# A change to a kernel

A Trainium2 kernel in raw Bass. Each change is traced through the code before it is run; then its result is given, and at the end why.

## The inputs

From the reference program:

~~~python
kernel_name = 'mk_vit_tower_cls_d2_tok_img768_r4_66144b'
~~~

The reference program's inputs, by name, type and shape:

~~~text
x: float32 [32, 3, 64, 64]
cls_tok: float32 [1, 1, 192]
L0_tok_W: float32 [192, 768]
L0_tok_b: float32 [192]
L0_attn_w_qkv: float32 [192, 576]
L0_attn_b_qkv: float32 [576]
L0_attn_w_l: float32 [12, 12]
L0_attn_b_l: float32 [12]
L0_attn_w_w: float32 [12, 12]
L0_attn_b_w: float32 [12]
L0_attn_w_proj: float32 [192, 192]
L0_attn_b_proj: float32 [192]
L0_ffn_norm_scale: float32 [192]
L0_ffn_gate_w: float32 [16, 192]
L0_ffn_gate_b: float32 [16]
L0_ffn_mlp1_w: float32 [16, 768, 192]
L0_ffn_mlp1_b: float32 [16, 768]
L0_ffn_mlp2_w: float32 [16, 192, 384]
L0_ffn_mlp2_b: float32 [16, 192]
L1_attn_Wb: float32 [192, 192]
L1_attn_bb: float32 [192]
L1_attn_Wd: float32 [192, 1]
L1_attn_bd: float32 [1]
L1_attn_Wi: float32 [192, 192]
L1_attn_bi: float32 [192]
L1_attn_gamma: float32 [192]
L1_attn_beta: float32 [192]
L1_ffn_router_w: float32 [192, 8]
L1_ffn_wi: float32 [8, 192, 768]
L1_ffn_wo: float32 [8, 768, 192]
~~~

## The kernel

This version passes the check below. Parts that the changes do not touch are left out, as marked.

~~~python
from contextlib import ExitStack
import concourse.bass as bass
from concourse import mybir
F32 = mybir.dt.float32
F32R = mybir.dt.float32r
ALU = mybir.AluOpType
ACT = mybir.ActivationFunctionType
AX_X = mybir.AxisListType.X
IMAGES, PATCHES, DIM = 32, 16, 192
SEQ = PATCHES + 1
TOKENS = IMAGES * SEQ
IMG_TILE = 7
TILE = IMG_TILE * SEQ
NTILES = -(-IMAGES // IMG_TILE)
TILE_IMGS = [min(IMG_TILE, IMAGES - IMG_TILE * i) for i in range(NTILES)]
ROWS = [n * SEQ for n in TILE_IMGS]
HALF = TOKENS // 2
KA, KB = 128, DIM - 128
PIX = 768
PIXC = PIX // 128
HEADS, HDIM = 12, 16
HG = HEADS // 2
HROWS = HG * SEQ
E0, F0, TOPK = 16, 384, 4
E1, F1 = 8, 768
C0, C1 = F0 // 128, F1 // 128
W1C = 768
W2C0, W2C1 = C0 * DIM, C1 * DIM
NBLK = DIM // 3
LIMIT = 7.0
EPS = 1e-5
PI = 3.14159265358979
TWO_PI_HI = 6.28125
TWO_PI_LO = 2 * PI - TWO_PI_HI
MAGIC = 12582912.0
def layout(blocks):
    at, out = 0, {}
    for name, n in blocks:
        out[name] = (at, n)
        at += n
    return out, at
# ... lines 42 to 44 left out
PK2, PK2_COLS = layout([
    ("scale", DIM), ("gate_a", E0), ("gate_b", E0), ("gb", E0), ("b1", E0 * 6),
    ("wall_a", 7 * NBLK), ("wall_b", 7 * NBLK), ("ball", 7), ("gamma", DIM), ("beta", DIM),
    ("sel", NBLK), ("rout_a", E1), ("rout_b", E1)])
RW, RW_COLS = layout([
    ("ones", 128), ("bv", DIM), ("bw", HEADS * SEQ), ("b2", DIM)])
def build(nc, xp, tokw, rows, pk1, pk2, w0, w1, out):
    ctx = ExitStack()
    with ctx:
        def sb(name, shape, dt=F32, stack=ctx):
            return stack.enter_context(nc.sbuf_tensor(name, shape, dt))
        def sem(name):
            return ctx.enter_context(nc.semaphore(name))
# ... lines 58 to 68 left out
        ssq = sb("ssq", [128, NTILES])
        gl = sb("gl", [128, NTILES, E0])
        gmax = sb("gmax", [128, NTILES])
        gsum = sb("gsum", [128, NTILES])
        grec = sb("grec", [128, NTILES])
        gexp = sb("gexp", [128, NTILES, E0])
        top8 = sb("top8", [128, NTILES, 8])
        above = sb("above", [128, NTILES, E0])
        equal = sb("equal", [128, NTILES, E0])
        same = [sb(f"same{k}", [128, NTILES, E0]) for k in range(2)]
        count = sb("count", [128, NTILES])
        comb = sb("comb", [128, NTILES, E0])
        eps_t = sb("eps_t", [128, 1])
        hpi_t = sb("hpi_t", [128, 1])
        eps_col, half_pi_col = eps_t[:, 0:1], hpi_t[:, 0:1]
        comb_t = sb("comb_t", [16, NTILES, 128])
        b1x = sb("b1x", [128, E0 * 6])
        xa_hi = sb("xa_hi", [128, TOKENS], F32R)
        xa_lo = sb("xa_lo", [128, TOKENS], F32R)
# ... lines 88 to 130 left out
        hid_hi = [sb(f"hid_hi{k}", [128, C1, TOKENS], F32R) for k in range(2)]
        hid_lo = [sb(f"hid_lo{k}", [128, C1, TOKENS], F32R) for k in range(2)]
        w2_hi = [sb(f"w2_hi{k}", [128, W2C1], F32R) for k in range(2)]
        w2_lo = [sb(f"w2_lo{k}", [128, W2C1], F32R) for k in range(2)]
        lin = sb("lin", [128, C0, TOKENS])
        glu = sb("glu", [128, C0, TOKENS])
        gact = sb("gact", [128, C0, TOKENS])
        aval = sb("aval", [128, C0, TOKENS])
        ps = ctx.enter_context(nc.psum_tensor("ps", [128, 8, 512], F32))
        def p1(name, r=128):
            a, n = PK1[name]
            return pk1_sb[0:r, a:a + n]
        def p2(name, r=128):
            a, n = PK2[name]
            return pk2_sb[0:r, a:a + n]
        def rw(name, r=1):
            a, n = RW[name]
            return rows_sb[0:r, a:a + n]
        def tile_cols(i):
            return slice(TILE * i, TILE * i + ROWS[i])
# ... lines 151 to 171 left out
        moe = [dict(raw1=[sem(f"m{k}_raw1_{j}") for j in range(2)], raw2=[sem(f"m{k}_raw2_{j}") for j in range(2)],
                    **{n: sem(f"m{k}_{n}") for n in ("w1_hi", "w1_lo", "w2_hi", "w2_lo", "up", "glu", "lin", "clamp",
                                                     "gact", "aval", "hid_hi", "hid_lo", "down", "y")})
               for k in range(2)]
        wall_mm, bvec_ready, dec_ready, inj_ready = (sem(n) for n in ("wall_mm", "bvec_ready", "dec_ready", "inj_ready"))
# ... lines 177 to 181 left out
        DOWN_BANKS = (0, 1, 2, 6, 7)
        LAYERS = [
            dict(E=E0, C=C0, W2=W2C0, dram=w0, s=moe[0]),
            dict(E=E1, C=C1, W2=W2C1, dram=w1, s=moe[1]),
        ]
        def periods(eng, n_experts, period):
            period(0, 0, 0, 0, True, True)
            period(1, 1, 0, 1, True, True)
            with eng.Fori(0, n_experts // 2 - 2) as i:
                period(2 * i + 2, 0, i + 1, 2, True, True)
                period(2 * i + 3, 1, i + 1, 2, True, True)
            period(n_experts - 2, 0, n_experts // 2 - 1, 2, True, False)
            period(n_experts - 1, 1, n_experts // 2 - 1, 2, True, False)
            period(n_experts, 0, n_experts // 2, 2, False, False)
        block = ctx.enter_context(nc.Block())
        @block.sync
        def _(sp):
# ... lines 199 to 204 left out
            def load1(layer, dram, e, k):
                sp.dma_start(raw1[k][:], dram[bass.ds(e, 1), :, 0:2 * W1C].rearrange("a p c -> (a p) c"))\
                  .then_inc(layer["s"]["raw1"][k], 16)
            def load2(layer, dram, e, k):
                n = layer["W2"]
                sp.dma_start(raw2[k][:, 0:n], dram[bass.ds(e, 1), :, 2 * W1C:2 * W1C + n].rearrange("a p c -> (a p) c"))\
                  .then_inc(layer["s"]["raw2"][k], 16)
            for n, layer in enumerate(LAYERS):
                s = layer["s"]
                for k in range(2):
                    if n:
                        sp.wait_ge(LAYERS[0]["s"]["w1_hi"], 2 * (E0 - 1 + k))
                        sp.wait_ge(LAYERS[0]["s"]["w1_lo"], 2 * (E0 - 1 + k))
                    load1(layer, layer["dram"], k, k)
                    if n:
                        sp.wait_ge(LAYERS[0]["s"]["w2_hi"], E0 - 1 + k)
                        sp.wait_ge(LAYERS[0]["s"]["w2_lo"], E0 - 1 + k)
                    load2(layer, layer["dram"], k, k)
                with sp.Fori(0, layer["E"] // 2 - 1) as i:
# ... lines 224 to 230 left out
            for i in range(NTILES):
                sp.wait_ge(moe[1]["y"], NTILES * (E1 - 1) + i + 1)
                sp.dma_start(out[tile_cols(i), :], h[0:ROWS[i], i, :]).then_inc(stored, 16)
            sp.wait_ge(stored, 16 * NTILES)
        @block.scalar
        def _(act):
            act.dma_start(ident[:], pk1[:, 0:128]).then_inc(ident_in, 16)
            act.dma_start(pk1_sb[:], pk1).then_inc(pk1_in, 16)
            act.dma_start(pk2_sb[:], pk2).then_inc(pk2_in, 16)
            act.dma_start(wmix[HROWS:HROWS + 1, 0].rearrange("p g n -> p (g n)"),
                          rows[0:1, RW["bw"][0]:RW["bw"][0] + HEADS * SEQ]).then_inc(bw_in, 16)
            def root(k):
                act.wait_ge(ln[k]["mean"], NTILES)
                act.wait_ge(cleared, 8)
                act.activation(sd[:], mv[:, :, 1], ACT.Sqrt, bias=eps_col).then_inc(ln[k]["sd"], 1)
            def evac_transposed(k, b0, n=KB):
                act.wait_ge(tr[k]["mm"], NTILES)
                act.activation(xt[:, 0, 0:4 * TILE].rearrange("p (t c) -> p t c", t=4),
                               ps[:, b0, :].rearrange("p (t c) -> p t c", t=4)[:, :, 0:TILE], ACT.Copy)\
                   .then_inc(tr[k]["act"], 1)
                act.activation(xt[:, 0, 4 * TILE:TOKENS], ps[:, b0 + 2, 0:ROWS[4]], ACT.Copy).then_inc(tr[k]["act"], 1)
                act.activation(xt[0:n, 1, 4 * TILE:TOKENS], ps[0:n, b0 + 2, 128:128 + ROWS[4]], ACT.Copy)\
                   .then_inc(tr[k]["act"], 1)
            def split_x(k, t):
                act.wait_ge(tr[t]["act"], 3)
                act.wait_ge(tr[t]["dve"], 1)
                act.activation(xa_hi[:], xt[:, 0, :], ACT.Copy).then_inc(xhi[k], 1)
                act.activation(xb_hi[:], xt[:, 1, :], ACT.Copy).then_inc(xhi[k], 1)
                act.activation(xb_hl[0:64, :], xt[0:64, 1, :], ACT.Copy).then_inc(xhi[k], 1)
            def split_w1(layer, e, k, pair, reused):
                s = layer["s"]
                act.wait_ge(s["raw1"][k], 16 * pair + 16)
                if reused:
                    act.wait_ge(s["up"], 6 * e - 6)
                for a in (0, W1C):
                    act.activation(w1_hi[k][:, a:a + W1C], raw1[k][:, a:a + W1C], ACT.Copy).then_inc(s["w1_hi"], 1)
            def split_w2(layer, e, k, pair, reused):
                s = layer["s"]
                act.wait_ge(s["raw2"][k], 16 * pair + 16)
                if reused:
                    act.wait_ge(s["down"], NTILES * e - NTILES)
                act.activation(w2_hi[k][:, 0:layer["W2"]], raw2[k][:, 0:layer["W2"]], ACT.Copy).then_inc(s["w2_hi"], 1)
            root(0)
            evac_transposed(0, 5)
            act.wait_ge(pk1_in, 16)
            for c, K in ((0, KA), (1, KB)):
                act.wait_ge(qk_mm, 2 * c + 2)
                act.activation(k_sb[0:K, c, :].rearrange("p (a b) -> p a b", a=2), ps[0:K, 4 * c + 2:4 * c + 4, 0:HALF],
                               ACT.Identity, bias=p1("bqk")[0:K, 2 + c:3 + c]).then_inc(k_ready, 1)
            act.wait_ge(q_ready, 2)
            for g in range(HG):
                act.activation(qg[0:KB, 1, :, g * SEQ:(g + 1) * SEQ], q_sb[0:KB, 1, :].rearrange("p (b n) -> p b n", n=SEQ),
                               ACT.Copy, scale=p1("wl")[0:KB, HEADS + g:HEADS + g + 1]).then_inc(qg_act, 1)
            for i, r in enumerate(ROWS):
                act.wait_ge(v_mm, i + 1)
                act.activation(v_pad[0:r, i].rearrange("p (q o) (k d) -> p q (o k) d", o=2, k=2)[:, :, 0:4:3, :],
                               ps[0:r, i, 0:DIM].rearrange("p (q o d) -> p q o d", o=2, d=HDIM), ACT.Copy).then_inc(v_ready, 1)
            for n in range(5):
                if n < 4:
                    act.wait_ge(sc_mm, n + 1)
                    act.activation(lg[0:HROWS, n, :], ps[0:HROWS, n, 0:HALF], ACT.Identity,
                                   bias=p1("bl")[0:HROWS, n // 2:n // 2 + 1]).then_inc(lg_ready, 1)
                if n:
                    act.wait_ge(lg_shift, n)
                    act.activation(prob[0:HROWS, n - 1, :], lg[0:HROWS, n - 1, :], ACT.Exp).then_inc(exp_ready, 1)
            split_w1(LAYERS[0], 0, 0, 0, False)
            split_w1(LAYERS[0], 1, 1, 0, False)
            evac_transposed(1, 0)
            root(1)
            act.wait_ge(ssq_ready, 2)
            act.activation(sd[:], ssq[:], ACT.Sqrt, bias=eps_col).then_inc(rms_sd, 1)
            evac_transposed(2, 0, 128)
            split_x(0, 2)
            def exps(k, E):
                act.wait_ge(rt[k]["shift"], 1)
                act.activation(gexp[:, :, 0:E], gexp[:, :, 0:E], ACT.Exp).then_inc(rt[k]["exp"], 1)
            def period0(p, k, pair, age, has_up, has_next):
                layer, s = LAYERS[0], moe[0]
                def linear(j):
                    act.wait_ge(s["up"], 6 * p + 2 * j + 2)
                    if age:
                        act.wait_ge(s["aval"], C0 * p - C0 + j + 1)
                    slot = 2 * ((2 * j + 1) % 3)
                    act.activation(lin[:, j, :].rearrange("p (a b) -> p a b", a=2), ps[:, slot:slot + 2, 0:HALF],
                                   ACT.Identity, bias=b1x[:, bass.ds(6 * p + 3 + j, 1)]).then_inc(s["lin"], 1)
                def gated(j):
                    act.wait_ge(s["glu"], C0 * p + j + 1)
                    if age:
                        act.wait_ge(s["aval"], C0 * p - C0 + j + 1)
                    act.activation(gact[:, j, :], glu[:, j, :], ACT.Gelu_apprx_sigmoid).then_inc(s["gact"], 1)
                def high(j, e, b):
                    act.wait_ge(s["aval"], C0 * e + j + 1)
                    if age > 1 and j == 0:
                        act.wait_ge(s["down"], NTILES * p - NTILES)
                    act.activation(hid_hi[b][:, j, :], aval[:, j, :], ACT.Copy).then_inc(s["hid_hi"], 1)
                if age:
                    high(2, p - 1, 1 - k)
                if has_up:
                    linear(0)
                    gated(0)
                    linear(1)
                    high(0, p, k)
                    gated(1)
                    linear(2)
                    gated(2)
                    high(1, p, k)
                if has_next:
                    split_w1(layer, p + 2, k, pair + 1, True)
                if has_up:
                    split_w2(layer, p, k, pair, age > 1)
                if age == 0:
                    exps(0, E0)
                if age == 1:
                    act.wait_ge(ct_mm, NTILES)
                    act.activation(comb_t[:, 0:4, 0:TILE], ps[0:E0, 7, :].rearrange("p (t c) -> p t c", t=4)[:, :, 0:TILE],
                                   ACT.Copy).then_inc(ct_ready, 1)
                    act.activation(comb_t[:, 4, 0:ROWS[4]], ps[0:E0, 6, 0:ROWS[4]], ACT.Copy).then_inc(ct_ready, 1)
            periods(act, E0, period0)
            root(2)
            evac_transposed(3, 5)
            split_w1(LAYERS[1], 0, 0, 0, False)
            split_w1(LAYERS[1], 1, 1, 0, False)
            halves = "p (b t) -> p b t"
            for c in range(3):
                act.wait_ge(wall_mm, c + 1)
                act.activation(bvec[:, c, :], ps[:, c, 0:HALF], ACT.Identity, bias=p2("ball")[:, c:c + 1])\
                   .then_inc(bvec_ready, 1)
            act.wait_ge(wall_mm, 4)
            act.activation(dec[:], ps[:, 6, 0:HALF], ACT.Sigmoid, bias=p2("ball")[:, 6:7]).then_inc(dec_ready, 1)
            act.wait_ge(nsq_ready, 1)
            act.activation(norm[:], norm[:], ACT.Sqrt).then_inc(norm_ready, 1)
            for c in range(3):
                act.wait_ge(wall_mm, 5 + c)
                act.activation(rmat[:, :, c, 3, :].rearrange("p t b -> p b t"),
                               ps[:, 3 + c, 0:HALF].rearrange(halves, t=SEQ), ACT.Identity,
                               bias=p2("ball")[:, 3 + c:4 + c]).then_inc(inj_ready, 1)
            act.wait_ge(ang_ready, 2)
            act.activation(sin_h[:], half_ang[:], ACT.Sin).then_inc(sin_ready, 1)
            act.activation(cos_h[:], habs[:], ACT.Sin, scale=-1.0, bias=half_pi_col).then_inc(sin_ready, 1)
            act.wait_ge(scan_done, 1)
            act.wait_ge(hx_ready, NTILES + 1)
            for c in range(3):
                act.activation(hz[0:64, c, 0:HALF].rearrange(halves, t=SEQ),
                               hs[0:64, :, c, :].rearrange("p t b -> p b t"), ACT.Copy).then_inc(hz_act, 1)
            for i, r in enumerate(ROWS):
                act.wait_ge(ht_mm, i + 1)
                act.activation(xw[0:r, i, :].rearrange("p (b c) -> p c b", c=3),
                               ps[0:r, i, 0:DIM].rearrange("p (c b) -> p c b", c=3), ACT.Copy).then_inc(ht_ready, 1)
            root(3)
            root(4)
            evac_transposed(4, 5, 128)
            split_x(1, 4)
            exps(1, E1)
            def period1(p, k, pair, age, has_up, has_next):
                layer, s = LAYERS[1], moe[1]
                for j in range(C1 if has_up else 0):
                    act.wait_ge(s["up"], 6 * p + j + 1)
                    if j == 0 and age > 1:
                        act.wait_ge(s["down"], NTILES * p - NTILES)
                    slot = 2 * (j % 3)
                    act.activation(hid_hi[k][:, j, :].rearrange("p (a b) -> p a b", a=2), ps[:, slot:slot + 2, 0:HALF],
                                   ACT.Relu).then_inc(s["hid_hi"], 1)
                if has_next:
                    split_w1(layer, p + 2, k, pair + 1, True)
                if has_up:
                    split_w2(layer, p, k, pair, age > 1)
            periods(act, E1, period1)
        @block.gpsimd
        def _(pool):
            pool.memset(eps_t[:], EPS).then_inc(cleared, 1)
            pool.memset(hpi_t[:], PI / 2).then_inc(cleared, 1)
            pool.memset(h[:], 0.0).then_inc(cleared, 1)
            pool.memset(mv[:], 1.0).then_inc(cleared, 1)
            pool.memset(ssq[:], 1.0).then_inc(cleared, 1)
            pool.memset(gl[:], 0.0).then_inc(cleared, 1)
            pool.memset(v_pad[:], 0.0).then_inc(cleared, 1)
            def low_w1(layer, e, k, pair, reused):
                s = layer["s"]
                if reused:
                    pool.wait_ge(s["up"], 6 * e - 6)
                for n, a in enumerate((0, W1C)):
                    pool.wait_ge(s["w1_hi"], 2 * e + n + 1)
                    pool.tensor_tensor(w1_lo[k][:, a:a + W1C], raw1[k][:, a:a + W1C], w1_hi[k][:, a:a + W1C].bitcast(F32),
                                       ALU.subtract).then_inc(s["w1_lo"], 1)
            def low_w2(layer, e, k, pair, reused):
                s, n = layer["s"], layer["W2"]
                if reused:
                    pool.wait_ge(s["down"], NTILES * e - NTILES)
                pool.wait_ge(s["w2_hi"], e + 1)
                pool.tensor_tensor(w2_lo[k][:, 0:n], raw2[k][:, 0:n], w2_hi[k][:, 0:n].bitcast(F32), ALU.subtract)\
                    .then_inc(s["w2_lo"], 1)
            def make_period(layer):
                def period(p, k, pair, age, has_up, has_next):
                    if has_next:
                        low_w1(layer, p + 2, k, pair + 1, True)
                    if has_up:
                        low_w2(layer, p, k, pair, age > 1)
                return period
            pool.wait_ge(pk1_in, 16)
            pool.wait_ge(ln[0]["xn"], NTILES)
            for i, r in enumerate(ROWS):
                pool.tensor_tensor(h[0:r, i, :], h[0:r, i, :], p1("bp", r), ALU.add).then_inc(hb_ready, 1)
            low_w1(LAYERS[0], 0, 0, 0, False)
            low_w1(LAYERS[0], 1, 1, 0, False)
            pool.wait_ge(ln[1]["xn"], NTILES)
            for i, r in enumerate(ROWS):
                pool.tensor_tensor(h[0:r, i, :], h[0:r, i, :], xn[0:r, i, :], ALU.add).then_inc(hx_ready, 1)
            periods(pool, E0, make_period(LAYERS[0]))
            low_w1(LAYERS[1], 0, 0, 0, False)
            low_w1(LAYERS[1], 1, 1, 0, False)
            pool.wait_ge(tr[3]["mm"], NTILES)
            pool.memset(hz[:], 0.0).then_inc(hx_ready, 1)
            pool.wait_ge(ln[2]["xn"], NTILES)
# ... lines 444 to 449 left out
        def _(dve):
# ... lines 451 to 469 left out
            def evac_transposed(k, b0, n=KB):
                dve.wait_ge(tr[k]["mm"], NTILES)
                dve.tensor_copy(xt[0:n, 1, 0:4 * TILE].rearrange("p (t c) -> p t c", t=4),
                                ps[0:n, b0 + 1, :].rearrange("p (t c) -> p t c", t=4)[:, :, 0:TILE]).then_inc(tr[k]["dve"], 1)
            def split_x(k):
                dve.wait_ge(xhi[k], 1)
                dve.tensor_tensor(xa_lo[:], xt[:, 0, :], xa_hi[:].bitcast(F32), ALU.subtract).then_inc(xlo[k], 1)
                dve.wait_ge(xhi[k], 2)
                dve.tensor_tensor(xb_hl[64:128, :], xt[64:128, 1, :], xb_hi[64:128, :].bitcast(F32), ALU.subtract)\
                   .then_inc(xlo[k], 1)
            def route(k, E, top, on_probs):
                s, n = rt[k], [0]
                def step(ins):
                    n[0] += 1
                    ins.then_inc(s["step"], 1)
                    dve.wait_ge(s["step"], n[0])
                g, x, c = gl[:, :, 0:E], gexp[:, :, 0:E], comb[:, :, 0:E]
                over = [128, NTILES, E]
                def each(v):
                    return v.unsqueeze(2).to_broadcast(over)
                def normalize(v):
                    step(dve.tensor_reduce(gsum[:], v, AX_X, ALU.add))
                    step(dve.reciprocal(grec[:], gsum[:]))
                dve.wait_ge(s["mm"], NTILES)
                bank = ps[:, 6, 0:NTILES * E].rearrange("p (t e) -> p t e", e=E)
                for tiles, m in ((slice(0, 4), TILE), (slice(4, 5), ROWS[4])):
                    if k == 0:
                        step(dve.tensor_tensor(gl[0:m, tiles, 0:E], bank[0:m, tiles, :], p2("gb", m).unsqueeze(1)
                                               .to_broadcast([m, tiles.stop - tiles.start, E]), ALU.add))
                    else:
                        step(dve.tensor_copy(gl[0:m, tiles, 0:E], bank[0:m, tiles, :]))
                step(dve.tensor_reduce(gmax[:], g, AX_X, ALU.max))
                dve.tensor_tensor(x, g, each(gmax[:]), ALU.subtract).then_inc(s["shift"], 1)
                key = g
                if on_probs:
                    dve.wait_ge(s["exp"], 1)
                    normalize(x)
                    step(dve.tensor_tensor(x, x, each(grec[:]), ALU.mult))
                    key = x
                for i in range(NTILES):
                    last = dve.max(top8[:, i, :], key[:, i, :])
                    if i < NTILES - 1:
                        last.then_inc(s["step"], 1)
                        n[0] += 1
                step(last)
                bound = top8[:, :, top - 1:top].to_broadcast(over)
                step(dve.tensor_tensor(above[:, :, 0:E], key, bound, ALU.is_gt))
                step(dve.tensor_reduce(count[:], above[:, :, 0:E], AX_X, ALU.add))
                step(dve.tensor_tensor(same[0][:, :, 0:E], key, bound, ALU.is_equal))
                step(dve.tensor_copy(equal[:, :, 0:E], same[0][:, :, 0:E]))
                src, d = 0, 1
                while d < E:
                    a, b = same[src], same[1 - src]
                    dve.tensor_copy(b[:, :, 0:d], a[:, :, 0:d]).then_inc(s["step"], 1)
                    n[0] += 1
                    step(dve.tensor_tensor(b[:, :, d:E], a[:, :, d:E], a[:, :, 0:E - d], ALU.add))
                    src, d = 1 - src, 2 * d
                place = same[src][:, :, 0:E]
                step(dve.tensor_tensor(place, place, each(count[:]), ALU.add))
                step(dve.scalar_tensor_tensor(place, place, float(top), equal[:, :, 0:E], ALU.is_le, ALU.mult))
                step(dve.tensor_tensor(place, place, above[:, :, 0:E], ALU.add))
                if not on_probs:
                    dve.wait_ge(s["exp"], 1)
                last = dve.tensor_tensor(c, place, x, ALU.mult)
                if not on_probs:
                    step(last)
                    normalize(c)
                    last = dve.tensor_tensor(c, c, each(grec[:]), ALU.mult)
                last.then_inc(s["comb"], 1)
# ... lines 539 to 541 left out
                dve.wait_ge(tok_mm, i + 1)
                dve.tensor_tensor(h[0:r, i, :], ps[0:r, i, 0:DIM], tokw_sb[0:r, PIXC, :], ALU.add).then_inc(h0_ready, 1)
            layer_norm(0, h, lambda i: dve.wait_ge(h0_ready, i + 1))
            evac_transposed(0, 5)
            dve.wait_ge(pk1_in, 16)
            delta = p1("delta", HROWS).unsqueeze(1).to_broadcast([HROWS, 2 * HEADS, SEQ])
            dve.tensor_tensor(wmix[0:HROWS].rearrange("p a g n -> p (a g) n"),
                              p1("ww", HROWS).unsqueeze(2).to_broadcast([HROWS, 2 * HEADS, SEQ]), delta, ALU.mult)\
               .then_inc(wmix_ready, 1)
            for c, K in ((0, KA), (1, KB)):
                dve.wait_ge(qk_mm, 2 * c + 1)
                dve.tensor_scalar(q_sb[0:K, c, :].rearrange("p (a b) -> p a b", a=2), ps[0:K, 4 * c:4 * c + 2, 0:HALF],
                                  p1("bqk")[0:K, c:c + 1], HDIM ** -0.5, ALU.add, ALU.mult).then_inc(q_ready, 1)
            dve.wait_ge(q_ready, 2)
            for c, K, g0 in ((0, KA, 0), (0, KA, HG), (1, KB, HG)):
                for g in range(g0, g0 + HG):
                    dve.tensor_scalar(qg[0:K, c, :, g * SEQ:(g + 1) * SEQ], q_sb[0:K, c, :].rearrange("p (b n) -> p b n", n=SEQ),
                                      p1("wl")[0:K, HEADS * c + g:HEADS * c + g + 1], None, ALU.mult).then_inc(qg_dve, 1)
            for n in range(5):
                by = [HROWS, IMAGES // 2, SEQ]
                if n < 4:
                    x = lg[0:HROWS, n, :].rearrange("p (b m) -> p b m", m=SEQ)
                    dve.wait_ge(lg_ready, n + 1)
                    dve.tensor_reduce(smax[0:HROWS, n, :], x, AX_X, ALU.max).then_inc(smax_ready, 1)
                    dve.wait_ge(smax_ready, n + 1)
                    dve.tensor_tensor(x, x, smax[0:HROWS, n, :].unsqueeze(2).to_broadcast(by), ALU.subtract)\
                       .then_inc(lg_shift, 1)
                if n:
                    y = prob[0:HROWS, n - 1, :].rearrange("p (b m) -> p b m", m=SEQ)
                    dve.wait_ge(exp_ready, n)
                    dve.tensor_reduce(ssum[0:HROWS, n - 1, :], y, AX_X, ALU.add).then_inc(ssum_ready, 1)
                    dve.wait_ge(ssum_ready, n)
                    dve.reciprocal(srec[0:HROWS, n - 1, :], ssum[0:HROWS, n - 1, :]).then_inc(srec_ready, 1)
                    dve.wait_ge(srec_ready, n)
                    dve.tensor_tensor(y, y, srec[0:HROWS, n - 1, :].unsqueeze(2).to_broadcast(by), ALU.mult)\
                       .then_inc(prob_ready, 1)
            for i, r in enumerate(ROWS):
                dve.wait_ge(mix_mm, i + 1)
                if i >= 2:
                    dve.wait_ge(tr[1]["mm"], i - 1)
                ni = TILE_IMGS[i]
                by = [r, HEADS, ni, SEQ]
                dve.tensor_tensor(abd[i % 2][0:r, :, 0:r].rearrange("p g (b n) -> p g b n", n=SEQ),
                                  ps[0:r, 4 + i % 2, 0:HEADS * SEQ].rearrange("p (g n) -> p g n", n=SEQ).unsqueeze(2)
                                  .to_broadcast(by),
                                  p1("mask", r)[:, 0:ni].unsqueeze(1).unsqueeze(3).to_broadcast(by), ALU.mult)\
                   .then_inc(abd_ready, 1)
            evac_transposed(1, 0)
            for i, r in enumerate(ROWS):
                dve.wait_ge(proj_mm, i + 1)
                dve.wait_ge(hb_ready, i + 1)
                dve.tensor_tensor(h[0:r, i, :], ps[0:r, 3 + i, 0:DIM], h[0:r, i, :], ALU.add).then_inc(h1_ready, 1)
            layer_norm(1, h, lambda i: dve.wait_ge(h1_ready, i + 1))
            dve.wait_ge(rms_sd, 1)
            dve.wait_ge(ln[1]["xn"], NTILES)
            dve.reciprocal(rstd[:], sd[:]).then_inc(rms_rs, 1)
            dve.wait_ge(rms_rs, 1)
            dve.wait_ge(pk2_in, 16)
            for i, r in enumerate(ROWS):
                dve.scalar_tensor_tensor(xw[0:r, i, :], xn[0:r, i, :], rstd[0:r, i:i + 1], p2("scale", r), ALU.mult, ALU.mult)\
                   .then_inc(t_ready, 1)
            b1v = b1x[:].rearrange("p (e j) -> p e j", j=6)
            p2b = p2("b1").rearrange("p (e j) -> p e j", j=6)
            dve.tensor_copy(b1v[:, :, 0:C0], p2b[:, :, 0:C0]).then_inc(b1_ready, 1)
            dve.tensor_scalar(b1v[:, :, C0:6], p2b[:, :, C0:6], 1.0, None, ALU.add).then_inc(b1_ready, 1)
            evac_transposed(2, 0, 128)
            split_x(0)
            def add_expert(s, p, k, i, age):
                r = ROWS[i]
                dve.wait_ge(s["down"], NTILES * p - NTILES + i + 1)
                if age > 1 or i:
                    dve.wait_ge(s["y"], NTILES * p - NTILES + i)
                dve.scalar_tensor_tensor(h[0:r, i, :], ps[0:r, DOWN_BANKS[i], 0:DIM], comb[0:r, i, bass.ds(p - 1, 1)],
                                         h[0:r, i, :], ALU.mult, ALU.add).then_inc(s["y"], 1)
            def bias_rows():
                for i, r in enumerate(ROWS):
                    dve.wait_ge(b2_mm, i + 1)
                    dve.wait_ge(hx_ready, i + 1)
                    dve.tensor_tensor(h[0:r, i, :], ps[0:r, 6 + i % 2, 0:DIM], h[0:r, i, :], ALU.add)\
                       .then_inc(base_ready, 1)
                dve.wait_ge(rt[0]["comb"], 1)
                dve.wait_ge(base_ready, NTILES)
            def period0(p, k, pair, age, has_up, has_next):
                s = moe[0]
                def gate(j):
                    dve.wait_ge(s["up"], 6 * p + 2 * j + 1)
                    if age:
                        dve.wait_ge(s["gact"], C0 * p - C0 + j + 1)
                    slot = 2 * ((2 * j) % 3)
                    dve.tensor_scalar(glu[:, j, :].rearrange("p (a b) -> p a b", a=2), ps[:, slot:slot + 2, 0:HALF],
                                      b1x[:, bass.ds(6 * p + j, 1)], LIMIT, ALU.add, ALU.min).then_inc(s["glu"], 1)
                def clamp(j):
                    dve.wait_ge(s["lin"], C0 * p + j + 1)
                    dve.tensor_scalar(lin[:, j, :], lin[:, j, :], 1.0 + LIMIT, 1.0 - LIMIT, ALU.min, ALU.max)\
                       .then_inc(s["clamp"], 1)
                def value(j, e, again):
                    dve.wait_ge(s["clamp"], C0 * e + j + 1)
                    dve.wait_ge(s["gact"], C0 * e + j + 1)
                    if again:
                        dve.wait_ge(s["hid_lo"], C0 * e - C0 + j + 1)
                    dve.tensor_tensor(aval[:, j, :], gact[:, j, :], lin[:, j, :], ALU.mult).then_inc(s["aval"], 1)
                def low(j, e, b):
                    dve.wait_ge(s["hid_hi"], C0 * e + j + 1)
                    if age > 1 and j == 0:
                        dve.wait_ge(s["down"], NTILES * p - NTILES)
                    dve.tensor_tensor(hid_lo[b][:, j, :], aval[:, j, :], hid_hi[b][:, j, :].bitcast(F32), ALU.subtract)\
                       .then_inc(s["hid_lo"], 1)
                def add(i):
                    if age:
                        add_expert(s, p, k, i, age)
                if age:
                    low(1, p - 1, 1 - k)
                    value(2, p - 1, age > 1)
                if has_up:
                    gate(0)
                    clamp(0)
                if age:
                    low(2, p - 1, 1 - k)
                if has_up:
                    gate(1)
                    value(0, p, age > 0)
                    clamp(1)
                    gate(2)
                    low(0, p, k)
                    value(1, p, age > 0)
                if age != 1:
                    add(0)
                if has_up:
                    clamp(2)
                if age == 1:
                    bias_rows()
                    add(0)
                for i in range(1, NTILES):
                    add(i)
                if age == 0:
                    route(0, E0, TOPK, False)
            dve.wait_ge(b1_ready, 2)
            periods(dve, E0, period0)
            layer_norm(2, h, lambda i: dve.wait_ge(moe[0]["y"], NTILES * (E0 - 1) + i + 1))
            evac_transposed(3, 5)
            n = [0]
            def step(ins):
                n[0] += 1
                ins.then_inc(rot_step, 1)
                dve.wait_ge(rot_step, n[0])
            step(dve.memset(hs[:, :, 3, :], 1.0))
            dve.wait_ge(bvec_ready, 3)
            step(dve.tensor_tensor(bsq[:], bvec[:], bvec[:], ALU.mult))
            step(dve.tensor_tensor(norm[:], bsq[:, 0, :], bsq[:, 1, :], ALU.add))
            dve.tensor_tensor(norm[:], norm[:], bsq[:, 2, :], ALU.add).then_inc(nsq_ready, 1)
            dve.wait_ge(norm_ready, 1)
            step(dve.tensor_scalar(norm[:], norm[:], 1e-8, None, ALU.max))
            step(dve.tensor_scalar(turns[:], norm[:], 0.25 / PI, MAGIC, ALU.mult, ALU.add))
            step(dve.tensor_scalar(turns[:], turns[:], MAGIC, None, ALU.subtract))
            step(dve.tensor_scalar(half_ang[:], norm[:], 0.5, None, ALU.mult))
            step(dve.scalar_tensor_tensor(half_ang[:], turns[:], -TWO_PI_HI, half_ang[:], ALU.mult, ALU.add))
            step(dve.scalar_tensor_tensor(half_ang[:], turns[:], -TWO_PI_LO, half_ang[:], ALU.mult, ALU.add))
            dve.tensor_scalar(half_ang[:], half_ang[:], 3.1415925, -3.1415925, ALU.min, ALU.max).then_inc(ang_ready, 1)
            dve.wait_ge(ang_ready, 1)
            dve.scalar_tensor_tensor(habs[:], half_ang[:], -1.0, half_ang[:], ALU.mult, ALU.max).then_inc(ang_ready, 1)
            step(dve.reciprocal(rnorm[:], norm[:]))
            dve.wait_ge(sin_ready, 1)
            step(dve.tensor_tensor(rnorm[:], rnorm[:], sin_h[:], ALU.mult))
            step(dve.tensor_tensor(qv[:, 0, :], bvec[:, 2, :], rnorm[:], ALU.mult))
            step(dve.scalar_tensor_tensor(qv[:, 1, :], bvec[:, 1, :], -1.0, rnorm[:], ALU.mult, ALU.mult))
            step(dve.tensor_tensor(qv[:, 2, :], bvec[:, 0, :], rnorm[:], ALU.mult))
            dve.wait_ge(dec_ready, 1)
            by = [128, 3, HALF]
            d2 = dec[:].unsqueeze(1).to_broadcast(by)
            step(dve.scalar_tensor_tensor(dq[:], qv[:], 2.0, d2, ALU.mult, ALU.mult))
            dve.wait_ge(sin_ready, 2)
            step(dve.tensor_tensor(wq[:], dq[:], cos_h[:].unsqueeze(1).to_broadcast(by), ALU.mult))
            step(dve.tensor_tensor(qq[:], dq[:], qv[:], ALU.mult))
            step(dve.tensor_tensor(qx[:, 0:2, :], dq[:, 0:2, :], qv[:, 1:3, :], ALU.mult))
            step(dve.tensor_tensor(qx[:, 2, :], dq[:, 0, :], qv[:, 2, :], ALU.mult))
            step(dve.tensor_tensor(bsq[:], d2, qq[:], ALU.subtract))
            def entry(o, c):
                return rmat[:, :, o, c, :].rearrange("p t b -> p b t")
            def by_image(ap):
                return ap.rearrange("p (b t) -> p b t", t=SEQ)
            for o, (a, b) in enumerate(((1, 2), (2, 0), (0, 1))):
                step(dve.tensor_tensor(entry(o, o), by_image(bsq[:, a, :]), by_image(qq[:, b, :]), ALU.subtract))
            for o, c, pair, w, op in ((0, 1, 0, 2, ALU.subtract), (0, 2, 2, 1, ALU.add), (1, 0, 0, 2, ALU.add),
                                      (1, 2, 1, 0, ALU.subtract), (2, 0, 2, 1, ALU.subtract), (2, 1, 1, 0, ALU.add)):
                step(dve.tensor_tensor(entry(o, c), by_image(qx[:, pair, :]), by_image(wq[:, w, :]), op))
            dve.wait_ge(inj_ready, 3)
            step(dve.tensor_copy(hs[:, 0, 0:3, :], rmat[:, 0, :, 3, :]))
            m = [0]
            def scan_link(ins):
                m[0] += 1
                ins.then_inc(scan_step, 1)
                dve.wait_ge(scan_step, m[0])
            for t in range(1, SEQ):
                scan_link(dve.tensor_tensor(prod[:], rmat[:, t], hs[:, t - 1].unsqueeze(1)
                                            .to_broadcast([128, 3, 4, IMAGES // 2]), ALU.mult))
                last = dve.tensor_reduce(hs[:, t, 0:3, :], prod[:].rearrange("p o c b -> p o b c"), AX_X, ALU.add)
                if t < SEQ - 1:
                    scan_link(last)
            last.then_inc(scan_done, 1)
            dve.wait_ge(scan_done, 1)
            dve.wait_ge(hx_ready, NTILES + 1)
            for c in range(3):
                dve.tensor_copy(by_image(hz[64:128, c, HALF:TOKENS]), hs[64:128, :, c, :].rearrange("p t b -> p b t"))\
                   .then_inc(hz_dve, 1)
            layer_norm(3, xw, lambda i: dve.wait_ge(ht_ready, i + 1))
            dve.wait_ge(base2_ready, NTILES)
            for i, r in enumerate(ROWS):
                dve.wait_ge(ln[3]["xn"], i + 1)
                dve.tensor_tensor(xw[0:r, i, :], xw[0:r, i, :], p2("gamma", r), ALU.mult).then_inc(t_ready, 1)
            for i, r in enumerate(ROWS):
                dve.wait_ge(t_ready, NTILES + i + 1)
                dve.tensor_tensor(h[0:r, i, :], h[0:r, i, :], xw[0:r, i, :], ALU.add).then_inc(h3_ready, 1)
            layer_norm(4, h, lambda i: dve.wait_ge(h3_ready, i + 1))
            evac_transposed(4, 5, 128)
            split_x(1)
            route(1, E1, 1, True)
            dve.wait_ge(rt[1]["comb"], 1)
            def period1(p, k, pair, age, has_up, has_next):
                s = moe[1]
                for j in range(C1):
                    if has_up:
                        dve.wait_ge(s["hid_hi"], C1 * p + j + 1)
                        if j == 0 and age > 1:
                            dve.wait_ge(s["down"], NTILES * p - NTILES)
                        slot = 2 * (j % 3)
                        dve.scalar_tensor_tensor(hid_lo[k][:, j, :].rearrange("p (a b) -> p a b", a=2),
                                                 ps[:, slot:slot + 2, 0:HALF], 0.0,
                                                 hid_hi[k][:, j, :].bitcast(F32).rearrange("p (a b) -> p a b", a=2),
                                                 ALU.max, ALU.subtract).then_inc(s["hid_lo"], 1)
                if age:
                    for i in range(NTILES):
# ... lines 773 to 775 left out
        def _(pe):
            def transposes(k, src, ready, b0, twice):
                for i, r in enumerate(ROWS):
                    ready(i)
                    b, c = (b0, 128 * i) if i < 4 else (b0 + 2, 0)
                    pe.transpose(ps[:, b, c:c + r], src[0:r, i, 0:128], ident[0:r, 0:r])
                    b, c = (b0 + 1, 128 * i) if i < 4 else (b0 + 2, 128)
                    ins = pe.transpose(ps[0:KB, b, c:c + r], src[0:r, i, 128:DIM], ident[0:r, 0:r])
                    if twice:
                        ins = pe.matmul(ps[KB:128, b, c:c + r], src[0:r, i, 128:DIM], ident[0:r, 0:r], start=True,
                                        stop=True, skip_group_check=True)
                    ins.then_inc(tr[k]["mm"], 1)
            def xt_ready(k):
                pe.wait_ge(tr[k]["act"], 3)
                pe.wait_ge(tr[k]["dve"], 1)
            def group(dst, pairs):
                for n, (a, b) in enumerate(pairs):
                    ins = pe.matmul(dst, a, b, start=(n == 0), stop=(n == len(pairs) - 1), skip_group_check=True)
                return ins
# ... lines 795 to 804 left out
            for n, (c, which) in enumerate(((0, 0), (0, 1), (1, 0), (1, 1))):
                K = (KA, KB)[c]
# ... lines 807 to 837 left out
            def mix(i):
                r = ROWS[i]
                pe.wait_ge(prob_ready, 4)
                if i >= 2:
                    pe.wait_ge(abd_ready, i - 1)
                pairs = []
                for hf, K in ((0, HROWS + 1), (1, HROWS)):
                    both = prob[0:K, 2 * hf:2 * hf + 2, :].rearrange("p a b -> p (a b)")
                    pairs.append((both[:, tile_cols(i)], wmix[0:K, hf].rearrange("p g n -> p (g n)")))
                group(ps[0:r, 4 + i % 2, 0:HEADS * SEQ], pairs).then_inc(mix_mm, 1)
            def attend(i):
                r = ROWS[i]
                pe.wait_ge(abd_ready, i + 1)
                for q in range(HEADS // 2):
                    at = 32 * (q % 4)
                    b, c = (q // 4, 128 * i) if i < 4 else (2, 128 * (q // 4))
                    ins = group(ps[at:at + 32, b, c:c + r],
                                [(v_pad[0:r, i, g, :], abd[i % 2][0:r, g, 0:r]) for g in (2 * q, 2 * q + 1)])
                ins.then_inc(tr[1]["mm"], 1)
# ... lines 857 to 870 left out
            for i, r in enumerate(ROWS):
                group(ps[0:r, 6, i * E0:(i + 1) * E0], [
                    (xt[0:KA, 0, tile_cols(i)], p2("gate_a")),
                    (xt[0:KB, 1, tile_cols(i)], p2("gate_b", KB))]).then_inc(rt[0]["mm"], 1)
            def up(layer, p, k, age):
# ... lines 876 to 879 left out
                for j in range(6):
                    if age > 1 and j < 2:
                        pe.wait_ge(s["y"], NTILES * p - 2 * NTILES + 2 + j)
                    if layer is LAYERS[0]:
                        col = (j // 2 + C0 * (j % 2)) * 128
                        if j in (1, 3, 5) and not (first and j < 3):
                            pe.wait_ge(s["glu"], C0 * p + (0, 1, 2)[j // 2])
                        elif j in (0, 2, 4) and not (first and j < 3):
                            pe.wait_ge(s["lin"], C0 * p + (-1, 0, 1)[j // 2])
                    else:
                        col = j * 128
                        if not (first and j < 3):
                            pe.wait_ge(s["hid_lo"], C1 * p + j - 2)
                    slot = 2 * (j % 3)
                    a, b = slice(col, col + 128), slice(W1C + col, W1C + col + 128)
# ... lines 895 to 900 left out
                    ins.then_inc(s["up"], 1)
            def down(layer, p, k, age, has_up):
                s, C, b = layer["s"], layer["C"], 1 - k
                pe.wait_ge(s["hid_lo"], C * p)
                pe.wait_ge(s["w2_hi"], p)
                pe.wait_ge(s["w2_lo"], p)
                for i, r in enumerate(ROWS):
                    if i in (0, 2) and has_up:
                        if layer is LAYERS[0]:
                            pe.wait_ge(s["glu" if i else "lin"], C0 * p + (C0 if i else 2))
                        else:
                            pe.wait_ge(s["hid_lo"], C1 * p + (5 if i else 4))
                    elif age > 1 and (i > 2 or not has_up):
                        pe.wait_ge(s["y"], NTILES * p - 2 * NTILES + i + 1)
                    pairs = []
                    for c in range(C):
                        w = slice(c * DIM, (c + 1) * DIM)
                        pairs += [(hid_hi[b][:, c, tile_cols(i)], w2_hi[b][:, w]), (hid_hi[b][:, c, tile_cols(i)], w2_lo[b][:, w]),
                                  (hid_lo[b][:, c, tile_cols(i)], w2_hi[b][:, w])]
                    group(ps[0:r, DOWN_BANKS[i], 0:DIM], pairs).then_inc(s["down"], 1)
            def x_split(k):
                pe.wait_ge(xhi[k], 3)
                pe.wait_ge(xlo[k], 2)
            def make_period(layer, after, extra):
                def period(p, k, pair, age, has_up, has_next):
                    if has_up:
                        up(layer, p, k, age)
                    if age == after:
                        extra()
                    if age:
                        down(layer, p, k, age, has_up)
                return period
            def bias_rows():
                pe.wait_ge(rt[0]["comb"], 1)
                for i, r in enumerate(ROWS):
                    b, c = (7, 128 * i) if i < 4 else (6, 0)
                    pe.transpose(ps[0:E0, b, c:c + r], comb[0:r, i, :], ident[0:r, 0:r]).then_inc(ct_mm, 1)
                pe.wait_ge(ct_ready, 2)
                for i, r in enumerate(ROWS):
                    if i >= 2:
                        pe.wait_ge(base_ready, i - 1)
                    pe.matmul(ps[0:r, 6 + i % 2, 0:DIM], comb_t[:, i, 0:r], rw("b2", E0), start=True, stop=True)\
                      .then_inc(b2_mm, 1)
                pe.wait_ge(base_ready, NTILES)
            x_split(0)
            periods(pe, E0, make_period(LAYERS[0], 1, bias_rows))
            transposes(3, xn, lambda i: pe.wait_ge(ln[2]["xn"], i + 1), 5, False)
            xt_ready(3)
# ... lines 949 to 971 left out
            def combined():
                pe.wait_ge(rt[1]["comb"], 1)
            periods(pe, E1, make_period(LAYERS[1], 0, combined))
def lay_out(a):
    import numpy as np
    def ab(w):
        second = np.zeros((128, w.shape[1]), w.dtype)
        second[0:KB] = w[KA:DIM]
        return w[0:KA], second
    def every_row(v):
        return np.broadcast_to(v[None], (128, DIM))
    def pack(where, cols, parts, n=128):
        out = np.zeros((n, cols), np.float32)
        for name, (at, width) in where.items():
            p = parts[name]
            out[0:p.shape[0], at:at + width] = p
        return out
# ... lines 989 to 1016 left out
    def comps(w):
        return w.reshape(-1, NBLK, 3).transpose(0, 2, 1).reshape(-1, DIM)
# ... lines 1019 to 1023 left out
    rout_a, rout_b = ab(a["L1_ffn_router_w"])
    b1 = a["L0_ffn_mlp1_b"].reshape(E0, F0, 2).transpose(0, 2, 1).reshape(E0 * 6, 128).T
    pk2 = pack(PK2, PK2_COLS, {
        "scale": every_row(a["L0_ffn_norm_scale"]), "gamma": every_row(a["L1_attn_gamma"]), "beta": every_row(a["L1_attn_beta"]),
        "gate_a": gate_a, "gate_b": gate_b, "gb": np.broadcast_to(a["L0_ffn_gate_b"], (128, E0)), "b1": b1,
        "wall_a": wall_a, "wall_b": wall_b,
        "ball": np.concatenate([ball, ball]), "sel": np.concatenate([np.eye(NBLK, dtype=np.float32)] * 2),
        "rout_a": rout_a, "rout_b": rout_b})
    def expert_blocks(first, second):
        E, C = first.shape[0], second.shape[1] // 128
        tail = first[:, KA:DIM]
        second = second.reshape(E, C, 128, DIM).transpose(0, 2, 1, 3).reshape(E, 128, C * DIM)
        return np.concatenate([first[:, 0:KA], np.concatenate([tail, tail], axis=1), second], axis=2)
    m1 = a["L0_ffn_mlp1_w"].reshape(E0, F0, 2, DIM).transpose(0, 3, 2, 1).reshape(E0, DIM, 2 * F0)
    w0 = expert_blocks(m1, a["L0_ffn_mlp2_w"].transpose(0, 2, 1))
    w1 = expert_blocks(a["L1_ffn_wi"], a["L1_ffn_wo"])
    return {"xp": xp, "tokw": tokw, "rows": rows, "pk1": pk1, "pk2": pk2, "w0": w0, "w1": w1}
def kernel(**inputs):
# ... lines 1042 to 1046 left out
    for name, v in lay_out({k: np.asarray(v) for k, v in inputs.items()}).items():
        v = np.ascontiguousarray(v)
        arrays[f"in_{name}"] = v
        args.append(nc.dram_tensor(f"in_{name}", v.shape, mybir.dt.from_np(v.dtype), kind="ExternalInput").ap())
    args.append(nc.dram_tensor("out_rows", (TOKENS, DIM), F32, kind="ExternalOutput").ap())
# ... lines 1052 to 1055 left out
~~~

## The check

Each version is built for the chip and then run in the instruction-level simulator with its race detector on. The run must end, and the outputs must be finite and agree with the reference within bounds. A version can fail by a data race, a semaphore race, a deadlock, NaN or inf, wrong values, a read of memory that it has not written, or a refusal by the build. The simulator fills memory that was never written with NaN and refuses most reads of bytes that still belong to an earlier tile.

## Change 1, to the kernel above

~~~diff
--- before.py
+++ after.py
@@ -323,8 +323,6 @@
                     if age > 1 and j == 0:
                         act.wait_ge(s["down"], NTILES * p - NTILES)
                     act.activation(hid_hi[b][:, j, :], aval[:, j, :], ACT.Copy).then_inc(s["hid_hi"], 1)
-                if age:
-                    high(2, p - 1, 1 - k)
                 if has_up:
                     linear(0)
                     gated(0)
@@ -338,6 +336,7 @@
                     split_w1(layer, p + 2, k, pair + 1, True)
                 if has_up:
                     split_w2(layer, p, k, pair, age > 1)
+                    high(2, p, k)
                 if age == 0:
                     exps(0, E0)
                 if age == 1:
@@ -634,11 +633,11 @@
                     dve.wait_ge(s["lin"], C0 * p + j + 1)
                     dve.tensor_scalar(lin[:, j, :], lin[:, j, :], 1.0 + LIMIT, 1.0 - LIMIT, ALU.min, ALU.max)\
                        .then_inc(s["clamp"], 1)
-                def value(j, e, again):
-                    dve.wait_ge(s["clamp"], C0 * e + j + 1)
-                    dve.wait_ge(s["gact"], C0 * e + j + 1)
-                    if again:
-                        dve.wait_ge(s["hid_lo"], C0 * e - C0 + j + 1)
+                def value(j):
+                    dve.wait_ge(s["clamp"], C0 * p + j + 1)
+                    dve.wait_ge(s["gact"], C0 * p + j + 1)
+                    if age:
+                        dve.wait_ge(s["hid_lo"], C0 * p - C0 + j + 1)
                     dve.tensor_tensor(aval[:, j, :], gact[:, j, :], lin[:, j, :], ALU.mult).then_inc(s["aval"], 1)
                 def low(j, e, b):
                     dve.wait_ge(s["hid_hi"], C0 * e + j + 1)
@@ -650,29 +649,29 @@
                     if age:
                         add_expert(s, p, k, i, age)
                 if age:
-                    low(1, p - 1, 1 - k)
-                    value(2, p - 1, age > 1)
+                    low(2, p - 1, 1 - k)
                 if has_up:
                     gate(0)
                     clamp(0)
-                if age:
-                    low(2, p - 1, 1 - k)
-                if has_up:
                     gate(1)
-                    value(0, p, age > 0)
+                    value(0)
                     clamp(1)
                     gate(2)
                     low(0, p, k)
-                    value(1, p, age > 0)
-                if age != 1:
-                    add(0)
+                    value(1)
+                if age == 1:
+                    bias_rows()
+                add(0)
                 if has_up:
                     clamp(2)
-                if age == 1:
-                    bias_rows()
-                    add(0)
-                for i in range(1, NTILES):
-                    add(i)
+                add(1)
+                if has_up:
+                    low(1, p, k)
+                add(2)
+                if has_up:
+                    value(2)
+                add(3)
+                add(4)
                 if age == 0:
                     route(0, E0, TOPK, False)
             dve.wait_ge(b1_ready, 2)
~~~

### Trace

1. The diff, hunk by hunk.
 - ACT `period0`, first hunk: removes `if age: high(2, p - 1, 1 - k)` from the head of the period (aval[:, 2], hid_hi[1-k], semaphores aval and hid_hi).
 - ACT, second hunk: adds `high(2, p, k)` after `split_w2`, under `has_up`, ahead of the `age == 0` and `age == 1` tails.
 - DVE, third hunk: `value(j)` now uses p only. It waits clamp and gact at 3p+j+1, and if age waits hid_lo at 3p-3+j+1.
 - DVE, fourth hunk: `low(2, p - 1, 1 - k)` leads the period, and `low(1, p, k)` and `value(2)` move into the same period between the adds. At age 1 `bias_rows()` comes before `add(0)` and `clamp(2)`. PSUM banks touched are 6 and 7 (bias), DOWN_BANKS (adds) and the unchanged gate slots.

2. Are the counters still in index order? On DVE a period gives hid_lo in the order low(2,p-1), low(0,p), low(1,p), so the counts are 3p, 3p+1, 3p+2. aval gets value(0), value(1), value(2) as 3p+1, 3p+2, 3p+3. hid_hi on ACT gets high(0), high(1), high(2) with the same numbers. Each threshold therefore names the intended chunk.

3. Could `value(j)` overwrite aval[:, j] while it is still being read? The readers are high(j,p-1) on ACT and low(j,p-1) on DVE. `dve.wait_ge(s["hid_lo"], C0 * p - C0 + j + 1)` at p=1, j=2 needs 3, which is low(2,0), issued at the head of period 1. That low itself waited hid_hi >= 3, so both readers are covered. At p=0 nothing earlier has read aval. At p=7, j=1 the wait needs 20, which is low(1,6) from period 6.

4. Are the hid buffers protected against the earlier down? high(2,p,k) has no down wait of its own. It follows high(0,p,k) on ACT, which did `act.wait_ge(s["down"], NTILES * p - NTILES)` at age 2, covering all of down(p-2). low(1,p,k) and the next period's low(2,p,k) similarly follow low(0,p,k) on DVE. This access is closed.

5. lin, glu and gact: linear(2) in period p waits aval >= 3p, which is value(2) of period p-1 and is now produced there. gated(2) waits the same count. gate(2) waits gact >= 3p. These waits still cover value(2), the reader of lin and gact, and gated(2), the reader of glu.

6. Period 0 (p=0, age 0) by hand.
 - DVE: gate0, clamp0, gate1, value0, clamp1, gate2, low0, value1, clamp2, low1, value2, route. The adds do nothing.
 - ACT: linear0, gated0, linear1, high0, gated1, linear2, gated2, high1, split_w1(2), split_w2(0), high2, exps.
 - low1 waits hid_hi >= 2. high1 needs aval >= 2, which value1 has already given.
 - high2 waits aval >= 3, from value2. value2 waits only clamp and gact at 3.
 - split_w1(2) waits up >= 6. The last up group waits glu >= 2 at most, which gate1 gives.
 - exps waits shift from route, which DVE reaches after value2. Route then waits for exp, which ACT reaches after high2.
 Does anything block? Nothing in the printed lines does, so period 0 ends with aval = 3, hid_hi = 3, hid_lo = 2 and comb = 1.

7. Period 1 (p=1, k=1, age 1).
 - DVE: low(2,0) waits hid_hi >= 3, which is met, and hid_lo becomes 3. Then gate0, clamp0, gate1, value0, clamp1, gate2, low0, value1, leaving aval = 5. Next comes `bias_rows()`.
 - PE: up(1) finishes, because the gates and linears release its slots. Then `extra()` is bias_rows: comb >= 1 holds, the comb transposes raise ct_mm to 5, and `pe.wait_ge(ct_ready, 2)` stands before the first b2 matmul.
 - ACT: linear0 to high(1,1) need aval up to 5, which is available. split_w1(3) needs up >= 12, given by up(1). split_w2(1) has no down wait at age 1. Next is the added `high(2, p, k)`.

8. Who gives ct_ready? Only the `age == 1` tail of ACT, `act.activation(comb_t[...]).then_inc(ct_ready, 1)` twice, and it now stands behind high(2,1,1). That call begins with `act.wait_ge(s["aval"], C0 * e + j + 1)`, which is 3+2+1 = 6. aval is at 5. The sixth increment is value(2) in DVE period 1, which comes after bias_rows, add(0), clamp(2), add(1), low(1) and add(2).

9. Can DVE get past bias_rows without ct_ready? Its first line is `dve.wait_ge(b2_mm, i + 1)`, so it needs b2_mm >= 1. The only b2_mm increments are PE's `pe.matmul(ps[0:r, 6 + i % 2, ...]).then_inc(b2_mm, 1)`, after `pe.wait_ge(ct_ready, 2)`. The chain closes:
 - ACT waits aval 6, from DVE's value(2).
 - DVE waits b2_mm 1, from PE.
 - PE waits ct_ready 2, from ACT.
 The Trainium skill's PSUM page has ScalarE and VectorE queues as strict FIFO, and each engine runs its own instruction stream, so a blocked wait is not overtaken. PE's reorder window pulls only LDWEIGHTS ahead, not matmuls past a semaphore wait. Could moving bias_rows alone be to blame? Even in its old place, after clamp(2), it would precede value(2), so the position of high(2) before the comb_t copies is what ties the knot.

10. Was the earlier form free of this? There high(2,1) ran at the head of ACT's period 2, after the comb_t copies, and value(2,1) ran in DVE's period 2. ct_ready therefore did not depend on aval 6.

11. Remaining places, briefly.
 - In middle periods (p=6, age 2), add(i) waits down(5), and down(5) waits hid_lo >= 18, from low(2,5) at the head of DVE's period. It also waits lin >= 20 and glu >= 21, both reached before the adds. add(2) then leads to value(2) and on to high(2) with no return edge.
 - In the last period (p=16, has_up False), low(2,15) uses hid_hi 48, which ACT produced in period 15.
 - New operands keep their engines, dtypes and SBUF placement, and no allocation changes.
 - The left-out lines of `up` are its opening waits and matmuls. They cannot supply aval, b2_mm or ct_ready to the closed chain, whose three increments are all printed.

12. Weighing. Periods 0 and 1 show no unordered access up to the stop: aval, hid and lin are all covered in steps 3 to 5. The three-way cycle in period 1 is independent of timing. The run is expected to stop with ACT on aval 6, DVE on b2_mm 1 and PE on ct_ready 2, which is a deadlock.

Verdict before the run: it deadlocks (chance of passing: 2 in 100).

### Result

The version deadlocked.

~~~text
DeadlockException: Deadlock detected!
simulate(): machine quiescent with 28 timeline(s) still parked — deadlock:
  Core 0: DVE waits for PE, PE waits for ACT, ACT waits for DVE.
  The program has branches, so an instruction said to be still to come may never run.
  Core 0: DVE is stuck at I-1306 (EventSemaphore, just before kernel.py:619): b2_mm (Sem199) is 0 and must be >= 1. PE I-2814 (Matmult, kernel.py:941) would add 1, but PE is stuck at it; 4 more instructions would add to it.
  Core 0: PE is stuck at I-2814 (Matmult, kernel.py:941): ct_ready (Sem1
~~~

## Trying a fix

Steps 7 to 9 found this cycle. The message has DVE (I-1306) at `b2_mm`, 0 against 1, and PE (I-2814) at `ct_ready`; it is cut before that count and ACT's own line. Step 9's added `high(2, p, k)` must follow both `comb_t` copies.

~~~diff
--- before.py
+++ after.py
@@ -337,5 +337,4 @@
                 if has_up:
                     split_w2(layer, p, k, pair, age > 1)
-                    high(2, p, k)
                 if age == 0:
                     exps(0, E0)
@@ -345,4 +344,6 @@
                                    ACT.Copy).then_inc(ct_ready, 1)
                     act.activation(comb_t[:, 4, 0:ROWS[4]], ps[0:E0, 6, 0:ROWS[4]], ACT.Copy).then_inc(ct_ready, 1)
+                if has_up:
+                    high(2, p, k)
             periods(act, E0, period0)
             root(2)
~~~

ACT now gives `ct_ready` 2 before it waits for `aval` 6, so PE gives `b2_mm` and DVE reaches `value(2)`. In period 0, `exps` comes before `high(2, 0, 0)`, but `route` issues `shift` after `value(2)` and never waits for `hid_hi`. Chunk order, buffers and thresholds stay. Later periods had not run, so a fault hidden there is the remaining risk; their printed waits show no returning edge. A pass is likely. Chance of passing: 90 in 100.

The patched version passed the check.

The pass confirms that the cycle in period 1 is gone and that no later period hid a second fault in the simulator; the patched version was not run on a chip. The patch cures the fault and keeps the whole change. `high(2, p, k)` gives up its place ahead of `exps` in period 0 and of the `ct_mm` wait in period 1. The try's "must follow both `comb_t` copies" is too strong: by the code, `clamp(2)` and `value(2)` ahead of `bias_rows()` would also open the cycle, untested.

## Why change 1 failed

The rule comes from the code: a wait may not stand before an increment that its own satisfaction needs. Before the change, period 1 kept it, because ACT raised `ct_ready` in that period and waited for `aval` 6, from expert 1's third chunk, only at the head of period 2.

A chip would hang too (not run): the Trainium skill's page on debugging hangs names an unsatisfiable set of semaphore waits as a cause.

The trace in hindsight. The trace's forecast of a deadlock was right. Steps 8 and 9 decided it, and they hold.

The first run settles that period 0 did not block and that DVE, PE and ACT form the cycle. Step 11 mentions the left-out opening lines of `up`, but the finding does not rest on them. The patched version, whose repair only reorders ACT, supports the closing of the hid, aval and lin reuse in steps 3 to 5 in the simulator.

To carry over. When a producer step is moved into an earlier period of a multi-engine pipeline, list what stands behind its new wait on the same engine, and check that the other engines can reach the awaited increment without any of those later signals, especially in one-off periods such as `age == 1`.
